# A change to a kernel

A Trainium2 kernel in raw Bass. Each change is traced through the code before it is run; then its result is given, and at the end why.

## The inputs

From the reference program:

~~~python
kernel_name = 'mk_vit_tower_cls_d1_tok_img768_r4_720362'
~~~

The reference program's inputs, by name, type and shape:

~~~text
x: float32 [16, 3, 96, 96]
cls_tok: float32 [1, 1, 192]
L0_tok_W_emb: float32 [768, 192]
L0_tok_b_emb: float32 [192]
L0_tok_pos_embedding: float32 [1, 37, 192]
L0_tok_cls_token: float32 [1, 1, 192]
L0_attn_qkv_w: float32 [576, 192]
L0_attn_out_w: float32 [192, 192]
L0_attn_anchor_q: float32 [1, 12, 192]
L0_attn_w_local: float32 []
L0_attn_w_stride: float32 []
L0_attn_w_global: float32 []
L0_ffn_Wg: float32 [192, 8]
L0_ffn_W1: float32 [8, 192, 768]
L0_ffn_b1: float32 [8, 768]
L0_ffn_W2: float32 [8, 768, 192]
L0_ffn_b2: float32 [8, 192]
~~~

## The kernel

This version passes the check below. Parts that the changes do not touch are left out, as marked.

~~~python
from contextlib import ExitStack
import numpy as np
import concourse.bass as bass
from concourse import mybir
F32 = mybir.dt.float32
F32R = mybir.dt.float32r
I32 = mybir.dt.int32
U32 = mybir.dt.uint32
ALU = mybir.AluOpType
ACT = mybir.ActivationFunctionType
AX = mybir.AxisListType
IMAGES = 16
CH, SIDE, PATCH = 3, 96, 16
GRID = SIDE // PATCH
D = 192
SEQ = GRID * GRID + 2
TOK = IMAGES * SEQ
PER = 3
GTOK = PER * SEQ
GROUPS = -(-IMAGES // PER)
HALF = D // 2
HEADS, HD = 12, 16
HH = HEADS // 2
ANCH = 12
HA = HH * ANCH
WIN, STRIDE = 12, 3
NH2 = TOK // 2
KS = 4
KCH = CH * PATCH * PATCH // 128
E, DF = 8, 768
FCH = DF // 128
TOP = 2
SLOTS = 128
REGION = -(-TOK // SLOTS)
TILES = (TOP * TOK - E) // SLOTS + E
EMPTY = E * REGION
ROW = D + 2
PASS = DF // 2
AHEAD = 4
POOL_W1 = 3
NS = 6
EPS_LN = 1e-5
EPS_DEN = 1e-6
ROWS = IMAGES * GRID
def group(g):
    n = min(PER, IMAGES - PER * g)
    return g * GTOK, n * SEQ, n
CONSTS = {
# ... lines 49 to 62 left out
OFF = {}
# ... lines 64 to 67 left out
CONST_COLS = _at
def constants():
    c = np.zeros((128, CONST_COLS), np.float32)
    def put(name, a):
        p, n = CONSTS[name]
        c[:p, OFF[name]:OFF[name] + n] = a.reshape(p, n)
# ... lines 74 to 97 left out
def build(nc, x, cls_tok, w_emb, b_emb, pos_emb, cls0, qkv_w, out_w, anchor_q, w_loc, w_str, w_glo,
          wg, w1, b1, w2, b2, consts, out):
    sent = nc.dram_tensor("sent", (EMPTY + 1, SLOTS, ROW), F32).ap()
    sums = nc.dram_tensor("sums", (TOK + SLOTS, D), F32).ap()
    with ExitStack() as ctx:
        def pool(stack):
            def sb(name, shape, dt=F32):
                return stack.enter_context(nc.sbuf_tensor(name, shape, dt))
            return sb
        def sem(name):
            return ctx.enter_context(nc.semaphore(name))
        ps = [ctx.enter_context(nc.psum_tensor(f"ps{i}", [128, 512], F32)) for i in range(8)]
        sb = pool(ctx)
# ... lines 111 to 113 left out
        mv = sb("mv", [GTOK, GROUPS, 2])
        rstd = sb("rstd", [GTOK, GROUPS])
        epsv = sb("epsv", [GTOK, 1])
        ones = sb("ones", [GTOK, 128])
        row = sb("row", [GTOK, GROUPS, TOP, ROW])
        blank = sb("blank", [SLOTS, ROW])
        wgs = sb("wgs", [HALF, 2, E])
        b2s = sb("b2s", [E, D])
        x2T = sb("x2T", [HALF, 2, 2, GTOK])
        comb = sb("comb", [GTOK, GROUPS, E])
        pair = sb("pair", [GTOK, GROUPS, TOP, E])
        rank = sb("rank", [GTOK, E])
        cmpa = sb("cmpa", [GTOK, E, E])
        cmpb = sb("cmpb", [GTOK, E, E])
        sel = sb("sel", [GTOK, GROUPS, TOP, E])
        both = sb("both", [GTOK, GROUPS, E])
        run = sb("run", [GTOK, GROUPS + 1, E])
        pick = sb("pick", [GTOK, TOP, E])
        best = sb("best", [GTOK, GROUPS, TOP])
        place = sb("place", [GTOK, TOP])
        index = sb("index", [GTOK, GROUPS, TOP], U32)
        diff = sb("diff", [GTOK, GROUPS, 3])
        w1s = sb("w1s", [HALF + 1, E, 2, DF])
        w2_ahead = ctx.enter_context(ExitStack())
        pool(w2_ahead)("w2_ahead", [128, AHEAD, FCH, D])
        attn = ExitStack()
        sb = pool(attn)
        wT = sb("wT", [HALF, 2, 3 * D])
        woT = sb("woT", [HALF, 2, D])
        aqT = sb("aqT", [HA, 2, HH, HD])
        aq = sb("aq", [HALF, 2, HA])
        aqs = sb("aqs", [GTOK, D])
        wv = sb("wv", [GTOK, 4])
        wvn = sb("wvn", [GTOK, 4])
        anc = [sb(f"anc{i}", [HA, 2, HD]) for i in range(4)]
        hbase = sb("hbase", [GTOK, D])
        ktok = sb("ktok", [GTOK + 1, KS, D])
        XW = PER * (GTOK + SEQ)
# ... lines 152 to 154 left out
        sb = pool(emb)
# ... lines 156 to 165 left out
        sb = pool(attn)
# ... lines 167 to 172 left out
        kT = sb("kT", [HALF, 3, 2, GTOK])
        ksum = sb("ksum", [HALF, GROUPS, 2, PER])
        prod = sb("prod", [GTOK, 3, D])
        den = sb("den", [GTOK, 3, HEADS])
        qsc = sb("qsc", [GTOK, 2, 3, D])
        reca = sb("reca", [HA, 2, 2, PER])
        qgT = sb("qgT", [HALF, 2, 2, GTOK])
        qas = sb("qas", [HA, 2, 2, GTOK])
        qlb = sb("qlb", [HALF, 2, 2, HH, GTOK])
        kvb = sb("kvb", [HALF, 2, 2, 2 * PER, HALF])
        at = sb("at", [GTOK, 2, HEADS, GTOK])
        oT = sb("oT", [HALF, 2, 2, GTOK])
        attn.close()
        w2_ahead.close()
        moe = ctx.enter_context(ExitStack())
        sb = pool(moe)
        w2s = sb("w2s", [128, E, FCH, D])
        w1hi = sb("w1hi", [HALF + 1, E, 2, DF], F32R)
        cT = sb("cT", [E, TOK])
        first = sb("first", [GTOK, GROUPS, D])
        full = sb("full", [1, E, REGION])
# ... lines 194 to 203 left out
        def const(name):
            p, n = CONSTS[name]
            return cst[:p, OFF[name]:OFF[name] + n]
# ... lines 207 to 213 left out
        before = const("before")
# ... lines 215 to 219 left out
        w1_in, w2_in, sent_blank, sent_in, sums_in, out_done = (
            sem(n) for n in ("w1_in", "w2_in", "sent_blank", "sent_in", "sums_in", "out_done"))
        added = sem("added")
        xs_in = [sem(f"xs_in{i}") for i in range(NS)]
        pe_wt, pe_xt, pe_emb, pe_xht, pe_qk, pe_v, pe_kt, pe_kb, pe_qt, pe_qa, pe_qg = (
            sem("pe_" + n) for n in ("wt", "xt", "emb", "xht", "qk", "v", "kt", "kb", "qt", "qa", "qg"))
        pe_kv, pe_sc, pe_o, pe_p, pe_x2t, pe_lg, pe_ct, pe_h, pe_y, pe_b2 = (
            sem("pe_" + n) for n in ("kv", "sc", "o", "p", "x2t", "lg", "ct", "h", "y", "b2"))
# ... lines 228 to 231 left out
        dv_min, dv_f, dv_ks, dv_kb, dv_da, dv_q, dv_qa, dv_kv, dv_at, dv_h2, dv_x2 = (
            sem("dv_" + n) for n in ("min", "f", "ks", "kb", "da", "q", "qa", "kv", "at", "h2", "x2"))
# ... lines 234 to 237 left out
        ac_exp, ac_v, ac_kt, ac_qlb, ac_qx, ac_gt, ac_qg, ac_o, ac_x2t, ac_whi, ac_ex, ac_ct = (
            sem("ac_" + n) for n in ("exp", "v", "kt", "qlb", "qx", "gt", "qg", "o", "x2t", "whi", "ex", "ct"))
        ac_xhi, ac_hid, ac_ht, ac_y = (sem("ac_" + n) for n in ("xhi", "hid", "ht", "y"))
        gp = sem("gp")
        gp_sel, gp_eps, gp_zero, gp_base, gp_anc, gp_one, gp_att, gp_vx, gp_v, gp_blank, gp_row, gp_wlo = (
            sem("gp_" + n) for n in ("sel", "eps", "zero", "base", "anc", "one", "att", "vx", "v", "blank", "row", "wlo"))
        block = ctx.enter_context(nc.Block())
        def patches_of(wh, k):
            return xT[:, k, :].rearrange("p (b s) -> p b s", s=SEQ)[:, :, 2:SEQ].rearrange(
                "p b (i w) -> p w i b", w=GRID)[:, 3 * wh:3 * wh + 3]
        def turned(u):
            return ps[u % 4][:, 0:3 * ROWS].rearrange("p (w i b) -> p w i b", w=3, b=IMAGES)
        def own_columns(g, kind, imgs):
            return qx[:, g % 2, kind].rearrange("p i (b x) -> p i b x", x=GTOK + SEQ)[:, :, 0:imgs, 0:SEQ]
        def by_image(bank, n, imgs):
            return bank.rearrange("p (i t) -> p i t", i=2)[:, :, 0:n].rearrange("p i (b s) -> p i b s", s=SEQ)
        w1lo = w1s[:].bitcast(F32R)
        def embedding_over(engine):
            engine.wait_ge(pe_emb, GROUPS)
            engine.wait_ge(pe_xht, GROUPS)
        def attention_over(engine):
            engine.wait_ge(pe_p, GROUPS)
            engine.wait_ge(dv_h2, GROUPS)
            engine.wait_ge(ac_o, GROUPS)
        @block.sync
        def _(sp):
            for i in range(GRID):
                sp.dma_start(ximg[i * IMAGES:(i + 1) * IMAGES].rearrange("p c y w -> p c (y w)"),
                             x.rearrange("b c (i y) w -> i b c (y w)", y=PATCH)[i]).then_inc(x_in, 16)
            sp.dma_start(wemb[:], w_emb.rearrange("(k p) c -> p k c", p=128)).then_inc(wemb_in, 16)
            sp.wait_ge(gp_zero, 2)
            sp.dma_start(posa[0:1, :], cls_tok.rearrange("a b d -> (a b) d")).then_inc(pos_in, 16)
            sp.dma_start(posa[1:SEQ, :], pos_emb[0]).then_inc(pos_in, 16)
            sp.dma_start(posb[1:2, :], cls0.rearrange("a b d -> (a b) d")).then_inc(pos_in, 16)
            sp.dma_start(posb[2:SEQ, :], b_emb.partition_broadcast(SEQ - 2)).then_inc(pos_in, 16)
            sp.dma_start(outw[:], out_w.rearrange("(r p) c -> p r c", p=HALF)).then_inc(outw_in, 16)
            sp.dma_start(wgs[:], wg.rearrange("(i p) e -> p i e", p=HALF)).then_inc(wg_in, 16)
            sp.dma_start(b2s[:], b2).then_inc(wg_in, 16)
            sp.wait_ge(x_in, 16 * GRID)
            sp.wait_ge(wemb_in, 16)
            for e in range(E):
                sp.dma_start(w1s[0:HALF, e], w1[e].rearrange("(i p) f -> p i f", p=HALF)).then_inc(w1_in, 16)
            sp.dma_start(w1s[HALF:HALF + 1, :, 1, :], b1.unsqueeze(0)).then_inc(w1_in, 16)
            sp.wait_ge(gp_blank, 1)
            sp.dma_start(sent.rearrange("r p c -> p r c"),
                         blank[:].unsqueeze(1).broadcast_to([SLOTS, EMPTY + 1, ROW])).then_inc(sent_blank, 16)
            sp.dma_start(sums[TOK:], blank[:, 0:D]).then_inc(sums_in, 16)
            def load_w2(e):
                sp.dma_start(w2s[:, e], w2[e].rearrange("(k p) c -> p k c", p=128)).then_inc(w2_in, 16)
            for e in range(AHEAD):
                load_w2(e)
            attention_over(sp)
            for e in range(AHEAD, E):
                load_w2(e)
            sp.wait_ge(dv_tab, 1)
            sp.wait_ge(sent_in, 16 * TOP * GROUPS)
            def load_tile(j):
                place_of = sp.value_load(tab[0:1, 1, j:j + 1], min_val=0, max_val=EMPTY)
                sp.dma_start(xs[:, j % NS, :], sent[bass.ds(place_of, 1)].rearrange("r p c -> p (r c)")).then_inc(xs_in[j % NS], 16)
            for j in range(NS):
                load_tile(j)
            for g in range(GROUPS):
                t0, n, _ = group(g)
                sp.wait_ge(dv_first, g + 1)
                sp.dma_start(sums[t0:t0 + n, :], first[0:n, g, :]).then_inc(sums_in, 16)
            for j in range(NS, TILES):
                sp.wait_ge(pe_tx, j - NS + 1)
                sp.wait_ge(added, 16 * (j - NS + 1))
                load_tile(j)
            sp.wait_ge(added, 16 * TILES)
            flat = out.rearrange("b s d -> (b s) d")
            sp.dma_start(flat.rearrange("(q r) c -> q (r c)", q=IMAGES),
                         sums[0:TOK].rearrange("(q r) c -> q (r c)", q=IMAGES)).then_inc(out_done, 16)
            sp.wait_ge(out_done, 16)
        @block.tensor
        def _(pe):
# ... lines 314 to 359 left out
            def xhat_turn(g):
                t0, n, _ = group(g)
                pe.wait_ge(dv_xh, g + 1)
                if g >= 2:
                    pe.wait_ge(ac_xht, g - 1)
                for i in range(2):
                    last = pe.transpose(ps[g % 2][0:HALF, i * GTOK:i * GTOK + n],
                                        xn[0:n, g, i * HALF:(i + 1) * HALF], ident[0:n, 0:n])
                last.then_inc(pe_xht, 1)
# ... lines 369 to 379 left out
            def project_qkv(g):
                t0, n, _ = group(g)
                if g == 0:
                    pe.wait_ge(ac_xht, GROUPS)
                if g >= 2:
                    pe.wait_ge(ac_qx, g - 1)
                elif g == 1:
                    pe.wait_ge(dv_f, 1)
                if g >= 1:
                    pe.wait_ge(ac_kt, g)
                for i in range(2):
                    last = pe.matmul(ps[2][0:n, 0:2 * D], xhT[:, i, t0:t0 + n], wT[:, i, 0:2 * D],
                                     start=(i == 0), stop=(i == 1))
                last.then_inc(pe_qk, 1)
                for i in range(2):
                    last = pe.matmul(ps[3][0:n, 0:D], xhT[:, i, t0:t0 + n], wT[:, i, 2 * D:3 * D],
                                     start=(i == 0), stop=(i == 1))
                last.then_inc(pe_v, 1)
            def project_out(g):
                t0, n, _ = group(g)
                pe.wait_ge(ac_o, g + 1)
                pe.wait_ge(ac_qg, min(g + 2, GROUPS))
                for i in range(2):
                    last = pe.matmul(ps[0][0:n, 0:D], oT[:, g % 2, i, 0:n], woT[:, i, :], start=(i == 0), stop=(i == 1))
                last.then_inc(pe_p, 1)
            def outputs(g, i):
                t0, n, imgs = group(g)
# ... lines 407 to 409 left out
                pe.wait_ge(gp_vx, HH * (g + 1))
                pe.wait_ge(ac_qg, g + 1)
                if g >= 1:
                    pe.wait_ge(ac_o, g)
                o = ps[7][0:HALF, i * GTOK:i * GTOK + w]
                for hh in range(HH):
# ... lines 416 to 422 left out
                if i == 1:
                    last.then_inc(pe_o, 1)
            def key_sums(g):
                t0, n, _ = group(g)
                pe.wait_ge(dv_f, g + 1)
                if g >= 1:
                    pe.wait_ge(dv_kb, g)
                pe.matmul(ps[4][0:n, 0:D], band[:, 0:n], ktok[:, g % KS, :], start=True, stop=True)
                pe.matmul(ps[4][0:n, D:2 * D], strided[0:n, 0:n], ktok[0:n, g % KS, :], start=True, stop=True).then_inc(pe_kb, 1)
            def turn_keys(g):
                t0, n, _ = group(g)
                pe.wait_ge(ac_v, g + 1)
                for i in range(2):
                    last = pe.transpose(ps[3][0:HALF, i * GTOK:i * GTOK + n], ktok[0:n, g % KS, i * HALF:(i + 1) * HALF],
                                        ident[0:n, 0:n])
                last.then_inc(pe_kt, 1)
            def turn_queries(g):
                t0, n, imgs = group(g)
                pe.wait_ge(dv_q, g + 1)
                pe.wait_ge(dv_f, min(g + 2, GROUPS))
                for kind in range(2):
                    for i in range(2):
                        c = (2 * kind + i) * GTOK
                        last = pe.transpose(ps[2][0:HALF, c:c + n], qsc[0:n, g % 2, kind, i * HALF:(i + 1) * HALF],
                                            ident[0:n, 0:n])
                last.then_inc(pe_qt, 1)
                if g >= 4:
                    pe.wait_ge(dv_cl, g - 3)
                for i in range(2):
                    last = pe.transpose(ps[1][0:HALF, i * GTOK:i * GTOK + n], qsc[0:n, g % 2, 2, i * HALF:(i + 1) * HALF],
                                        ident[0:n, 0:n])
                last.then_inc(pe_qt, 1)
            def through_anchors(g):
                t0, n, imgs = group(g)
                pe.wait_ge(ac_gt, g + 1)
                pe.wait_ge(dv_ks, g + 1)
                if g >= 2:
                    pe.wait_ge(dv_h2, g - 1)
                for i in range(2):
                    pe.matmul(ps[0][0:HA, i * GTOK:i * GTOK + n], aq[:, i, :], qgT[:, g % 2, i, 0:n],
                              start=True, stop=True)
                for i in range(2):
                    last = pe.matmul(ps[0][0:HA, 256 + i * PER:256 + i * PER + imgs], aq[:, i, :], ksum[:, g, i, 0:imgs],
                                     start=True, stop=True)
                last.then_inc(pe_qa, 1)
            def keys_values(g, m):
                t0, n, imgs = group(g)
                i, kind = m // 2, m % 2
                pe.wait_ge(gp_v, 2 * g + i + 1)
                if 4 * g + m >= 1:
                    pe.wait_ge(dv_kv, 4 * g + m)
                pe.matmul(ps[5][0:HALF, 0:imgs * HALF], ktok[0:n, g % KS, i * HALF:(i + 1) * HALF],
                          vm[0:n, g % 2, i, kind * PER:kind * PER + imgs, :],
                          start=True, stop=True).then_inc(pe_kv, 1)
            def scores(g, m):
                t0, n, _ = group(g)
                i = m // 2
                pe.wait_ge(ac_kt, g + 1)
                pe.wait_ge(ac_qlb, g + 1)
                if 4 * g + m >= 1:
                    pe.wait_ge(dv_at, 4 * g + m)
                pe.matmul(ps[6][0:n, 0:3 * n], kT[:, g % 3, i, 0:n],
                          qlb[:, g % 2, i, 3 * (m % 2):3 * (m % 2) + 3, 0:n],
                          start=True, stop=True).then_inc(pe_sc, 1)
            def from_anchors(g):
                t0, n, _ = group(g)
                pe.wait_ge(dv_qa, 2 * (g + 1))
                for i in range(2):
                    last = pe.matmul(ps[0][0:HALF, i * GTOK:i * GTOK + n], aqT[:, i].rearrange("p h d -> p (h d)"),
                                     qas[:, g % 2, i, 0:n], start=True, stop=True)
                last.then_inc(pe_qg, 1)
            def x2_turn(g):
                t0, n, _ = group(g)
                pe.wait_ge(dv_x2, g + 1)
                pe.wait_ge(ac_gt, min(g + 4, GROUPS))
                if g >= 1:
                    pe.wait_ge(dv_cl, g)
                for i in range(2):
                    last = pe.transpose(ps[1][0:HALF, i * GTOK:i * GTOK + n],
                                        row[0:n, g, 0, i * HALF:(i + 1) * HALF], ident[0:n, 0:n])
                last.then_inc(pe_x2t, 1)
            def logits(g):
                t0, n, _ = group(g)
                pe.wait_ge(ac_x2t, g + 1)
                for i in range(2):
                    last = pe.matmul(ps[1][0:n, 256:256 + E], x2T[:, g % 2, i, 0:n], wgs[:, i, :],
                                     start=(i == 0), stop=(i == 1))
                if g == 0:
                    last.then_inc(pe_lg, 1)
                else:
                    places(g - 1)
            def places(g):
                t0, n, _ = group(g)
                if g == GROUPS - 1:
                    pe.wait_ge(dv_cl, GROUPS)
                pe.wait_ge(dv_both, 2 * g + 2)
                pe.matmul(ps[1][0:n, 256 + E:256 + 2 * E], before[0:n, 0:n], both[0:n, g, :], start=True, stop=False)
                pe.matmul(ps[1][0:n, 256 + E:256 + 2 * E], ones[:, 0:n], run[:, g, :],
                          start=False, stop=True).then_inc(pe_lg, 1)
            pe.wait_ge(wg_in, 32)
            for t in range(GROUPS + 5):
                if 0 <= t - 3 < GROUPS:
                    through_anchors(t - 3)
                for m in range(4):
                    if 0 <= t - 3 < GROUPS:
                        keys_values(t - 3, m)
                        scores(t - 3, m)
                    if m == 1 and 0 <= t - 2 < GROUPS:
                        turn_queries(t - 2)
                    if m < 2 and 0 <= t - 4 < GROUPS:
                        outputs(t - 4, m)
                    if m == 1 and 0 <= t - 5 < GROUPS:
                        x2_turn(t - 5)
                    if m == 2:
                        if 0 <= t - 3 < GROUPS:
                            from_anchors(t - 3)
                        if 0 <= t - 1 < GROUPS:
                            key_sums(t - 1)
                            turn_keys(t - 1)
                        if 0 <= t - 5 < GROUPS:
                            logits(t - 5)
                if t < GROUPS:
                    project_qkv(t)
                if 0 <= t - 4 < GROUPS:
                    project_out(t - 4)
            places(GROUPS - 1)
            pe.matmul(ps[0][0:1, 0:E], ones[:, 0:1], run[:, GROUPS, :], start=True, stop=True).then_inc(pe_cnt, 1)
            pe.wait_ge(dv_c, GROUPS)
            for g in range(GROUPS):
                t0, n, _ = group(g)
                last = pe.transpose(ps[4 + g // 4][0:E, (g % 4) * GTOK:(g % 4) * GTOK + n], comb[0:n, g, :], ident[0:n, 0:n])
            last.then_inc(pe_ct, 1)
            pe.wait_ge(ac_ct, 2)
            for g in range(GROUPS):
# ... lines 557 to 559 left out
            def turn_tokens(j):
                pe.wait_ge(xs_in[j % NS], 16 * (j // NS + 1))
                if j >= 2:
                    pe.wait_ge(dv_xlo, j - 1)
                for i in range(2):
                    last = pe.transpose(ps[j % 2][0:HALF, i * SLOTS:(i + 1) * SLOTS],
                                        xs[:, j % NS, i * HALF:(i + 1) * HALF], ident)
                last.then_inc(pe_tx, 1)
# ... lines 568 to 582 left out
            def turn_hidden(j):
                if j >= 1:
                    pe.wait_ge(ac_ht, j)
                    pe.wait_ge(dv_ht, j)
                for c in range(2):
                    pe.wait_ge(dv_hid if c else ac_hid, j + 1)
                    for k in range(3):
                        last = pe.transpose(ps[4 + c][:, k * 128:(k + 1) * 128],
                                            hid[:, (3 * c + k) * 128:(3 * c + k + 1) * 128], ident)
                    last.then_inc(pe_th, 1)
            def answers(j, expert):
                if j >= 2:
                    pe.wait_ge(ac_y, j - 1)
                pe.wait_ge(ac_ht, j + 1)
                pe.wait_ge(dv_ht, j + 1)
                for k in range(FCH):
                    last = pe.matmul(ps[6 + j % 2][:, 0:D], hidT[:, k, :],
                                     w2s[:, bass.ds(expert, 1), k, :].rearrange("p e c -> p (e c)"),
                                     start=(k == 0), stop=(k == FCH - 1))
                last.then_inc(pe_y, 1)
            pe.wait_ge(dv_tab, 1)
            turn_tokens(0)
            turn_tokens(1)
            pe.wait_ge(ac_whi, E)
            pe.wait_ge(dv_wlo, E - POOL_W1)
            pe.wait_ge(gp_wlo, POOL_W1)
            pe.wait_ge(w1_in, 16 * (E + 1))
            experts = {}
            for j in range(TILES + 1):
# ... lines 612 to 625 left out
        def _(ve):
            links = [0]
            def link(ins):
                links[0] += 1
                ins.then_inc(dv, 1)
                ve.wait_ge(dv, links[0])
            ve.wait_ge(wv_in, 48)
            link(ve.tensor_reduce(wv[:, 3:4], wv[:, 0:3], AX.X, ALU.max))
            ve.tensor_scalar(wvn[:, 0:3], wv[:, 0:3], wv[:, 3:4], None, ALU.subtract).then_inc(dv_wv, 1)
            ve.wait_ge(ac_w, 1)
            link(ve.tensor_reduce(wv[:, 3:4], wv[:, 0:3], AX.X, ALU.add))
# ... lines 637 to 650 left out
            def moments(g, n, src):
                link(ve.bn_stats(stats[0:n, g, :], src))
                ve.bn_aggr(mv[0:n, g, :], stats[0:n, g, :]).then_inc(dv_var, 1)
            def normalise(g, n, src, dst, layer):
                ve.wait_ge(ac_root, GROUPS * layer + g + 1)
                link(ve.reciprocal(rstd[0:n, g:g + 1], rstd[0:n, g:g + 1]))
                return ve.tensor_scalar(dst, src, mv[0:n, g, 0:1], rstd[0:n, g:g + 1],
                                        ALU.subtract, ALU.mult)
# ... lines 659 to 669 left out
            def features(g):
                t0, n, _ = group(g)
                src = ps[2][0:n, 0:2 * D]
                ve.wait_ge(pe_qk, g + 1)
                if g >= 1:
                    ve.wait_ge(ac_exp, g)
                ve.tensor_scalar(qkmin[0:n, :], src, 0.0, None, ALU.min).then_inc(dv_min, 1)
                ve.wait_ge(ac_exp, g + 1)
                if g >= 2:
                    ve.wait_ge(dv_q, g - 1)
                if g >= KS:
                    ve.wait_ge(pe_kv, 4 * (g - KS + 1))
                link(ve.scalar_tensor_tensor(qtok[0:n, g % 2, :], src[:, 0:D], 0.0, qkexp[0:n, 0:D], ALU.max, ALU.add))
                ve.scalar_tensor_tensor(ktok[0:n, g % KS, :], src[:, D:2 * D], 0.0, qkexp[0:n, D:2 * D],
                                        ALU.max, ALU.add).then_inc(dv_f, 1)
            def scaled_queries(g):
                t0, n, _ = group(g)
                ve.tensor_tensor(prod[0:n, 2, :], qtok[0:n, g % 2, :], aqs[0:n, :], ALU.mult).then_inc(dv, 1)
                links[0] += 1
                ve.wait_ge(pe_kb, g + 1)
                ve.tensor_tensor(prod[0:n, 0:2, :], ps[4][0:n, 0:2 * D].rearrange("p (a c) -> p a c", a=2),
                                 qtok[0:n, g % 2, :].unsqueeze(1).broadcast_to([n, 2, D]), ALU.mult).then_inc(dv_kb, 1)
                ve.wait_ge(dv, links[0])
                ve.wait_ge(dv_kb, g + 1)
                link(ve.tensor_reduce(den[0:n], prod[0:n].rearrange("p a (h d) -> p a h d", d=HD), AX.X, ALU.add))
                link(ve.tensor_scalar(den[0:n], den[0:n], EPS_DEN, None, ALU.max))
                link(ve.reciprocal(den[0:n], den[0:n]))
                link(ve.tensor_tensor(den[0:n], den[0:n], wvn[0:n, 0:3].unsqueeze(2).broadcast_to([n, 3, HEADS]), ALU.mult))
                if g >= 2:
                    ve.wait_ge(pe_qt, 2 * (g - 1))
                ve.tensor_tensor(qsc[0:n, g % 2].rearrange("p a (h d) -> p a h d", d=HD),
                                 qtok[0:n, g % 2, :].rearrange("p (h d) -> p h d", d=HD).unsqueeze(1).broadcast_to([n, 3, HEADS, HD]),
                                 den[0:n].unsqueeze(3).broadcast_to([n, 3, HEADS, HD]), ALU.mult).then_inc(dv_q, 1)
            def image_key_sums(g):
                t0, n, imgs = group(g)
                ve.wait_ge(ac_kt, g + 1)
                ve.tensor_reduce(ksum[:, g, :, 0:imgs], kT[:, g % 3, :, 0:n].rearrange("p i (b s) -> p i b s", s=SEQ),
                                 AX.X, ALU.add).then_inc(dv_ks, 1)
            def over_anchors(g):
                t0, n, imgs = group(g)
                r = reca[:, g % 2, :, 0:imgs]
                ve.wait_ge(pe_qa, g + 1)
                link(ve.tensor_scalar(r, ps[0][0:HA, 256:256 + 2 * PER].rearrange("p (i b) -> p i b", i=2)[:, :, 0:imgs],
                                      EPS_DEN, None, ALU.max))
                link(ve.reciprocal(r, r))
                if g >= 2:
                    ve.wait_ge(pe_qg, g - 1)
                for i in range(2):
                    ve.tensor_tensor(qas[:, g % 2, i, 0:n].rearrange("p (b s) -> p b s", s=SEQ),
                                     ps[0][0:HA, i * GTOK:i * GTOK + n].rearrange("p (b s) -> p b s", s=SEQ),
                                     r[:, i, :].unsqueeze(2).broadcast_to([HA, imgs, SEQ]), ALU.mult).then_inc(dv_qa, 1)
            def own_blocks(g, m):
                t0, n, imgs = group(g)
                if g >= 2:
                    ve.wait_ge(pe_o, g - 1)
                ve.wait_ge(pe_kv, 4 * g + m + 1)
                i, kind = m // 2, m % 2
                ve.tensor_tensor(kvb[:, g % 2, i, kind * PER:kind * PER + imgs, :],
                                 ps[5][0:HALF, 0:imgs * HALF].rearrange("p (b c) -> p b c", c=HALF),
                                 blk.unsqueeze(1).broadcast_to([HALF, imgs, HALF]), ALU.mult).then_inc(dv_kv, 1)
            def windows(g, m):
                t0, n, _ = group(g)
                ve.wait_ge(pe_sc, 4 * g + m + 1)
                ve.tensor_tensor(at[0:n, g % 2, 3 * m:3 * m + 3, 0:n],
                                 ps[6][0:n, 0:3 * n].rearrange("p (a s) -> p a s", a=3),
                                 band[0:n, 0:n].unsqueeze(1).broadcast_to([n, 3, n]), ALU.mult).then_inc(dv_at, 1)
            def residual(g):
                t0, n, _ = group(g)
                ve.wait_ge(pe_p, g + 1)
                ve.tensor_tensor(h[0:n, g, :], ps[0][0:n, 0:D], h[0:n, g, :], ALU.add).then_inc(dv_h2, 1)
                ve.wait_ge(dv_h2, g + 1)
                moments(g, n, h[0:n, g, :])
            def take_logits(g):
                if g < GROUPS:
                    t0, n, _ = group(g)
                    ve.wait_ge(pe_lg, g + 1)
                    ins = ve.tensor_copy(pair[0:n, g, 0, :], ps[1][0:n, 256:256 + E])
                if g >= 1:
                    if g < GROUPS:
                        link(ins)
                    n1 = group(g - 1)[1]
                    ve.wait_ge(pe_lg, g + 1)
                    ins = ve.tensor_tensor(pair[0:n1, g - 1, 1, :], ps[1][0:n1, 256 + E:256 + 2 * E],
                                           const("region")[0:n1, :], ALU.add)
                ins.then_inc(dv_cl, 1)
            def route(g):
                ve.wait_ge(dv_cl, g + 1)
                if g < GROUPS:
                    t0, n, _ = group(g)
                    mine = pair[0:n, g, 0, :].unsqueeze(2).broadcast_to([n, E, E])
                    other = pair[0:n, g, 0, :].unsqueeze(1).broadcast_to([n, E, E])
                    link(ve.tensor_tensor(cmpa[0:n], other, mine, ALU.is_equal))
                    link(ve.tensor_tensor(cmpb[0:n], cmpa[0:n], tri[0:n].rearrange("p (a b) -> p a b", a=E), ALU.mult))
                    link(ve.tensor_tensor(cmpa[0:n], other, mine, ALU.is_gt))
                    link(ve.tensor_tensor(cmpb[0:n], cmpb[0:n], cmpa[0:n], ALU.add))
                    link(ve.tensor_reduce(rank[0:n], cmpb[0:n], AX.X, ALU.add))
                    ve.tensor_scalar(both[0:n, g, :], rank[0:n], float(TOP), None, ALU.is_lt).then_inc(dv_both, 1)
                    for k in range(TOP):
                        link(ve.tensor_scalar(sel[0:n, g, k, :], rank[0:n], float(k), None, ALU.is_equal))
                    ve.wait_ge(dv_both, 2 * g + 1)
                    ve.tensor_tensor(run[:, g + 1, :], run[:, g, :], both[:, g, :], ALU.add).then_inc(dv_both, 1)
                    ve.wait_ge(dv_both, 2 * g + 2)
                    link(ve.tensor_tensor(pick[0:n], sel[0:n, g], pair[0:n, g, 0:1, :].broadcast_to([n, TOP, E]), ALU.mult))
                    link(ve.tensor_reduce(best[0:n, g, :], pick[0:n], AX.X, ALU.add))
                    ve.tensor_tensor(diff[0:n, g, 0:1], best[0:n, g, 1:2], best[0:n, g, 0:1], ALU.subtract).then_inc(dv_diff, 1)
                    ve.wait_ge(dv_diff, g + 1)
                if g >= 1:
                    send(g - 1)
# ... lines 778 to 794 left out
            ve.wait_ge(gp_sel, 2)
            ve.wait_ge(consts_in, 16)
            ve.wait_ge(gp_att, 1)
            embedding_over(ve)
            for t in range(GROUPS + 5):
                for m in range(4):
                    if 0 <= t - 3 < GROUPS:
                        own_blocks(t - 3, m)
                        windows(t - 3, m)
                        if m == 0:
                            over_anchors(t - 3)
                if 0 <= t - 5 < GROUPS:
                    take_logits(t - 5)
                if 0 <= t - 1 < GROUPS:
                    scaled_queries(t - 1)
                    image_key_sums(t - 1)
                if t < GROUPS:
                    features(t)
                if 0 <= t - 4 < GROUPS:
                    residual(t - 4)
                if 0 <= t - 5 < GROUPS:
                    route(t - 5)
                if 0 <= t - 4 < GROUPS:
                    g = t - 4
                    n = group(g)[1]
                    normalise(g, n, h[0:n, g, :], row[0:n, g, 0, 0:D], 1).then_inc(dv_x2, 1)
            take_logits(GROUPS)
            route(GROUPS)
            ve.wait_ge(pe_cnt, 1)
            attention_over(ve)
            count, start, end, rest = (tiles[:, k, :] for k in range(4))
            link(ve.tensor_tensor(full[:], ps[0][0:1, 0:E].unsqueeze(2).broadcast_to([1, E, REGION]),
                                  const("full").rearrange("p (e r) -> p e r", e=E), ALU.is_gt))
            link(ve.tensor_reduce(count, full[:], AX.X, ALU.add))
            link(ve.tensor_tensor(ge[:, 0, 0:E, :], count.unsqueeze(1).broadcast_to([1, E, E]),
# ... lines 830 to 844 left out
            for e in range(E - POOL_W1):
                ve.wait_ge(ac_whi, POOL_W1 + e + 1)
                e += POOL_W1
                ve.tensor_tensor(w1lo[:, e], w1s[:, e], w1hi[:, e].bitcast(F32), ALU.subtract).then_inc(dv_wlo, 1)
            def tokens_low(j):
                ve.wait_ge(ac_xhi, j + 1)
                if j >= 2:
                    ve.wait_ge(pe_h, 2 * (j - 1))
                ve.tensor_tensor(xlo[0:HALF, j % 2], ps[j % 2][0:HALF, 0:2 * SLOTS].rearrange("p (i t) -> p i t", i=2),
                                 xhi[0:HALF, j % 2].bitcast(F32), ALU.subtract).then_inc(dv_xlo, 1)
            tokens_low(0)
            tokens_low(1)
# ... lines 857 to 873 left out
        def _(ac):
# ... lines 875 to 886 left out
            for w in (1, 3):
                ac.activation(xr[:, w], ximg[:, :, :, w * PATCH:(w + 1) * PATCH].rearrange("p c y x -> p (c y) x"),
                              ACT.Copy).then_inc(ac_xr, 1)
            ac.wait_ge(gp_zero, 1)
            for u in range(1, 2 * KCH, 2):
                wh, k = u // KCH, u % KCH
                ac.wait_ge(pe_xt, u + 1)
                ac.activation(patches_of(wh, k), turned(u), ACT.Copy).then_inc(ac_xt, 1)
            for m in range(4):
                i, r3 = m // 2, m % 2
                ac.wait_ge(pe_wt, m + 1)
                ac.activation(wT[:, i, 288 * r3:288 * (r3 + 1)], ps[4 + m][0:HALF, 0:288], ACT.Copy).then_inc(ac_wt, 1)
            ac.wait_ge(pe_wt, 5)
            ac.activation(woT[:].rearrange("p i c -> p (i c)"), ps[4][0:HALF, 0:2 * D], ACT.Copy).then_inc(ac_wt, 1)
            ac.wait_ge(pe_wt, 6)
            ac.activation(aq[:].rearrange("p i c -> p (i c)"), ps[5][0:HALF, 0:2 * HA], ACT.Copy).then_inc(ac_wt, 1)
            ac.activation(hbase[:], ps[5][0:GTOK, 192:192 + D], ACT.Copy).then_inc(ac_base, 1)
            ac.wait_ge(pe_wt, 7)
            ac.activation(aqs[:], ps[6][0:GTOK, 0:D], ACT.Copy).then_inc(ac_wt, 1)
            ac.wait_ge(gp_eps, 1)
            def root(g, layer):
                t0, n, _ = group(g)
                ac.wait_ge(dv_var, GROUPS * layer + g + 1)
                ac.activation(rstd[0:n, g:g + 1], mv[0:n, g, 1:2], ACT.Sqrt, bias=epsv[0:n, :]).then_inc(ac_root, 1)
            for g in range(GROUPS + 1):
# ... lines 912 to 918 left out
                ac.activation(xhT[:, :, t0:t0 + n],
                              ps[g % 2][0:HALF, 0:2 * GTOK].rearrange("p (i t) -> p i t", i=2)[:, :, 0:n],
                              ACT.Copy).then_inc(ac_xht, 1)
            def heads_out(g):
                t0, n, _ = group(g)
                ac.wait_ge(pe_o, g + 1)
                if g >= 2:
                    ac.wait_ge(pe_p, g - 1)
                ac.activation(oT[:, g % 2, :, 0:n],
                              ps[7][0:HALF, 0:2 * GTOK].rearrange("p (i t) -> p i t", i=2)[:, :, 0:n], ACT.Copy).then_inc(ac_o, 1)
            def spread(g):
                t0, n, imgs = group(g)
                ac.wait_ge(pe_qt, 2 * g + 1)
                if g >= 2:
                    ac.wait_ge(pe_sc, 4 * (g - 1))
                for i in range(2):
                    for hh in range(HH):
                        ins = ac.activation(qlb[:, g % 2, i, hh, 0:n], ps[2][0:HALF, i * GTOK:i * GTOK + n], ACT.Copy,
                                            scale=blk[:, hh * HD:hh * HD + 1])
                ins.then_inc(ac_qlb, 1)
                if g >= 2:
                    ac.wait_ge(pe_o, g - 1)
                ac.activation(own_columns(g, 0, imgs), by_image(ps[2][0:HALF, 2 * GTOK:4 * GTOK], n, imgs), ACT.Copy).then_inc(ac_qx, 1)
                ac.wait_ge(pe_qt, 2 * g + 2)
                if g >= 2:
                    ac.wait_ge(pe_qa, g - 1)
                ac.activation(qgT[:, g % 2, :, 0:n],
                              ps[1][0:HALF, 0:2 * GTOK].rearrange("p (i t) -> p i t", i=2)[:, :, 0:n], ACT.Copy).then_inc(ac_gt, 1)
            def weight(g):
                t0, n, _ = group(g)
                ac.wait_ge(dv_diff, g + 1)
                ac.activation(diff[0:n, g, 1:2], diff[0:n, g, 0:1], ACT.Exp).then_inc(ac_ex, 1)
            def x2_out(g):
                t0, n, _ = group(g)
                ac.wait_ge(pe_x2t, g + 1)
                if g >= 2:
                    ac.wait_ge(pe_lg, g - 1)
                ac.activation(x2T[:, g % 2, :, 0:n],
                              ps[1][0:HALF, 0:2 * GTOK].rearrange("p (i t) -> p i t", i=2)[:, :, 0:n],
                              ACT.Copy).then_inc(ac_x2t, 1)
            ac.wait_ge(gp_att, 2)
            embedding_over(ac)
            def weights_high(e):
                ac.activation(w1hi[:, e], w1s[:, e], ACT.Copy).then_inc(ac_whi, 1)
            for t in range(GROUPS + 5):
                if 0 <= t - 2 < GROUPS:
                    spread(t - 2)
                if 0 <= t - 4 < GROUPS:
                    heads_out(t - 4)
                if 0 <= t - 5 < GROUPS:
                    x2_out(t - 5)
                if 0 <= t - 3 < GROUPS:
                    g = t - 3
                    t0, n, imgs = group(g)
                    ac.wait_ge(pe_qg, g + 1)
                    if g >= 2:
                        ac.wait_ge(pe_o, g - 1)
                    ac.activation(own_columns(g, 1, imgs), by_image(ps[0][0:HALF, 0:2 * GTOK], n, imgs), ACT.Copy).then_inc(ac_qg, 1)
                if 0 <= t - 1 < GROUPS:
                    t0, n, _ = group(t - 1)
                    ac.wait_ge(pe_kt, t)
                    if t - 1 >= 3:
                        ac.wait_ge(pe_sc, 4 * (t - 3))
                    ac.activation(kT[:, (t - 1) % 3, :, 0:n],
                                  ps[3][0:HALF, 0:2 * GTOK].rearrange("p (i t) -> p i t", i=2)[:, :, 0:n], ACT.Copy).then_inc(ac_kt, 1)
                if t < GROUPS:
                    t0, n, _ = group(t)
                    ac.wait_ge(dv_min, t + 1)
                    if t >= 1:
                        ac.wait_ge(dv_f, t)
                    ac.activation(qkexp[0:n, :], qkmin[0:n, :], ACT.Exp).then_inc(ac_exp, 1)
                    ac.wait_ge(pe_v, t + 1)
                    if t >= 3:
                        ac.wait_ge(gp_vx, HH * (t - 2))
                    ac.activation(vtok[0:n, t % 3, :], ps[3][0:n, 0:D], ACT.Copy).then_inc(ac_v, 1)
                if 0 <= t - 6 < GROUPS:
                    weight(t - 6)
                if 0 <= t - 4 < GROUPS:
                    root(t - 4, 1)
                if t == GROUPS + 4:
                    for e in range(2):
                        weights_high(2 + e)
                if t == GROUPS + 3:
                    attention_over(ac)
                    ac.wait_ge(w1_in, 16 * (E + 1))
                    ac.wait_ge(gp_zero, 3)
                    for e in range(2):
                        weights_high(e)
            weight(GROUPS - 1)
            for c in range(2):
                lo, hi = 4 * c * GTOK, (4 * GTOK, TOK)[c]
                ac.wait_ge(pe_ct, 1)
                ac.activation(cT[:, lo:hi], ps[4 + c][0:E, 0:hi - lo], ACT.Copy).then_inc(ac_ct, 1)
            for e in range(4, E):
                weights_high(e)
            def tokens_high(j):
                ac.wait_ge(pe_tx, j + 1)
                if j >= 2:
                    ac.wait_ge(pe_h, 2 * (j - 1))
                ac.activation(xhi[0:HALF, j % 2], ps[j % 2][0:HALF, 0:2 * SLOTS].rearrange("p (i t) -> p i t", i=2),
                              ACT.Copy).then_inc(ac_xhi, 1)
            def weigh(j):
                ac.wait_ge(pe_y, j + 1)
                if j >= 2:
                    ac.wait_ge(added, 16 * (j - 1))
                ac.activation(ys[:, j % 2, :], ps[6 + j % 2][:, 0:D], ACT.Copy,
                              scale=xs[:, j % NS, D:D + 1]).then_inc(ac_y, 1)
            tokens_high(0)
            tokens_high(1)
            for j in range(TILES):
# ... lines 1029 to 1037 left out
                if j >= 1:
                    ac.wait_ge(pe_y, j)
                ac.activation(hidT[:, 0:3, :].rearrange("p k t -> p (k t)"), ps[4][:, 0:PASS], ACT.Copy).then_inc(ac_ht, 1)
            weigh(TILES - 1)
        @block.gpsimd
        def _(po):
            counts = {}
            def link(ins, signal=gp):
                counts[id(signal)] = counts.get(id(signal), 0) + 1
                ins.then_inc(signal, 1)
                po.wait_ge(signal, counts[id(signal)])
# ... lines 1049 to 1059 left out
            link(po.tensor_copy(blank[:, D + 1:ROW].bitcast(U32), const("number")[:, GROUPS:GROUPS + 1]), gp_blank)
            link(po.memset(qx[:], 0.0), gp_att)
            link(po.memset(both[:], 0.0), gp_sel)
            link(po.memset(run[:, 0, :], 0.0), gp_sel)
            link(po.memset(w1s[HALF:HALF + 1, :, 0, :], 0.0), gp_zero)
            def copy_row(g):
                n = group(g)[1]
                po.wait_ge(dv_x2, g + 1)
                link(po.tensor_copy(row[0:n, g, 1, 0:D], row[0:n, g, 0, 0:D]), gp_row)
            def scatter(g):
                n = group(g)[1]
                po.wait_ge(dv_row, g + 1)
                for k in range(TOP):
                    po.indirect_dma_start(sent.rearrange("r p c -> (r p) c"),
                                          bass.IndirectOffsetOnAxis(ap=index[0:n, g, k:k + 1], axis=0),
                                          row[0:n, g, k, :], None).then_inc(sent_in, 16)
            embedding_over(po)
            link(po.memset(vexp[:], 0.0), gp_att)
            for g in range(GROUPS):
# ... lines 1079 to 1088 left out
                if g >= 2:
                    po.wait_ge(pe_o, g - 1)
                for hh in range(HH):
                    link(po.tensor_copy(
                        vexp[0:n, g % 2].rearrange("p (i a) c -> p i a c", i=2)[:, :, hh, hh * HD:(hh + 1) * HD],
                        vtok[0:n, g % 3].rearrange("p (i c) -> p i c", i=2)[:, :, hh * HD:(hh + 1) * HD]), gp_vx)
            po.wait_ge(sent_blank, 16)
            for g in range(GROUPS - 4, GROUPS + 2):
                if g < GROUPS:
                    copy_row(g)
                if g >= GROUPS - 1:
                    for e in ((0,), (1,), (2,))[g - GROUPS + 1]:
                        po.wait_ge(ac_whi, e + 1)
                        link(po.tensor_tensor(w1lo[:, e], w1s[:, e], w1hi[:, e].bitcast(F32), ALU.subtract), gp_wlo)
                scatter(g - 2)
            po.wait_ge(sums_in, 16 * (GROUPS + 1))
            for j in range(TILES):
                po.wait_ge(ac_y, j + 1)
                if j >= 1:
                    po.wait_ge(added, 16 * j)
                po.indirect_dma_start(sums, bass.IndirectOffsetOnAxis(ap=xs[:, j % NS, D + 1:ROW].bitcast(U32), axis=0),
                                      ys[:, j % 2, :], None, compute_op=ALU.add).then_inc(added, 16)
            po.wait_ge(added, 16 * TILES)
_INS = ["x", "cls_tok", "L0_tok_W_emb", "L0_tok_b_emb", "L0_tok_pos_embedding", "L0_tok_cls_token",
        "L0_attn_qkv_w", "L0_attn_out_w", "L0_attn_anchor_q", "L0_attn_w_local", "L0_attn_w_stride",
        "L0_attn_w_global", "L0_ffn_Wg", "L0_ffn_W1", "L0_ffn_b1", "L0_ffn_W2", "L0_ffn_b2"]
def kernel(**inputs):
# ... lines 1116 to 1119 left out
    for name in _INS:
        a = np.ascontiguousarray(inputs[name])
        arrays[f"in_{name}"] = a
        args.append(nc.dram_tensor(f"in_{name}", a.shape, mybir.dt.from_np(a.dtype), kind="ExternalInput").ap())
    arrays["in_constants"] = constants()
    args.append(nc.dram_tensor("in_constants", (128, CONST_COLS), F32, kind="ExternalInput").ap())
    args.append(nc.dram_tensor("out", (IMAGES, SEQ, D), F32, kind="ExternalOutput").ap())
# ... lines 1127 to 1130 left out
~~~

## The check

Each version is built for the chip and then run in the instruction-level simulator with its race detector on. The run must end, and the outputs must be finite and agree with the reference within bounds. A version can fail by a data race, a semaphore race, a deadlock, NaN or inf, wrong values, a read of memory that it has not written, or a refusal by the build. The simulator fills memory that was never written with NaN and refuses most reads of bytes that still belong to an earlier tile. The race detector takes semaphore waits and drains, with what follows from them, as order. Queue order serves between TensorE's matmuls and transposes, except in the row-tile case below; on another engine it does not order a compute instruction's write after an earlier compute instruction's read, whatever the distance. It also counts as data races, when nothing orders them, two engines on one PSUM bank and 32-partition quadrant, reads included; two matmuls from different row tiles of one tiling mode into one bank and quadrant; and two Pool instructions in which different Q7 cores both read or both write the same 16 partitions, the cores being counted from each operand's start partition. A wait on an engine's compute instruction covers its earlier compute instructions. Most reads of SBUF or PSUM bytes last written under another tensor's name are refused, padding included.

## Change 1, to the kernel above

~~~diff
--- before.py
+++ after.py
@@ -120,6 +120,8 @@
         wgs = sb("wgs", [HALF, 2, E])
         b2s = sb("b2s", [E, D])
         x2T = sb("x2T", [HALF, 2, 2, GTOK])
+        woT = sb("woT", [HALF, 2, D])
+        oT = sb("oT", [HALF, 2, 2, GTOK])
         comb = sb("comb", [GTOK, GROUPS, E])
         pair = sb("pair", [GTOK, GROUPS, TOP, E])
         rank = sb("rank", [GTOK, E])
@@ -139,7 +141,6 @@
         attn = ExitStack()
         sb = pool(attn)
         wT = sb("wT", [HALF, 2, 3 * D])
-        woT = sb("woT", [HALF, 2, D])
         aqT = sb("aqT", [HA, 2, HH, HD])
         aq = sb("aq", [HALF, 2, HA])
         aqs = sb("aqs", [GTOK, D])
@@ -181,7 +182,6 @@
         qlb = sb("qlb", [HALF, 2, 2, HH, GTOK])
         kvb = sb("kvb", [HALF, 2, 2, 2 * PER, HALF])
         at = sb("at", [GTOK, 2, HEADS, GTOK])
-        oT = sb("oT", [HALF, 2, 2, GTOK])
         attn.close()
         w2_ahead.close()
         moe = ctx.enter_context(ExitStack())
@@ -256,9 +256,7 @@
             engine.wait_ge(pe_emb, GROUPS)
             engine.wait_ge(pe_xht, GROUPS)
         def attention_over(engine):
-            engine.wait_ge(pe_p, GROUPS)
-            engine.wait_ge(dv_h2, GROUPS)
-            engine.wait_ge(ac_o, GROUPS)
+            engine.wait_ge(pe_o, GROUPS)
         @block.sync
         def _(sp):
             for i in range(GRID):
@@ -456,6 +454,8 @@
                 t0, n, imgs = group(g)
                 pe.wait_ge(ac_gt, g + 1)
                 pe.wait_ge(dv_ks, g + 1)
+                if g >= 1:
+                    pe.wait_ge(ac_qg, g)
                 if g >= 2:
                     pe.wait_ge(dv_h2, g - 1)
                 for i in range(2):
@@ -527,6 +527,9 @@
                     if 0 <= t - 3 < GROUPS:
                         keys_values(t - 3, m)
                         scores(t - 3, m)
+                    if m == 0 and 0 <= t - 1 < GROUPS:
+                        key_sums(t - 1)
+                        turn_keys(t - 1)
                     if m == 1 and 0 <= t - 2 < GROUPS:
                         turn_queries(t - 2)
                     if m < 2 and 0 <= t - 4 < GROUPS:
@@ -536,15 +539,12 @@
                     if m == 2:
                         if 0 <= t - 3 < GROUPS:
                             from_anchors(t - 3)
-                        if 0 <= t - 1 < GROUPS:
-                            key_sums(t - 1)
-                            turn_keys(t - 1)
                         if 0 <= t - 5 < GROUPS:
                             logits(t - 5)
+                if 0 <= t - 4 < GROUPS:
+                    project_out(t - 4)
                 if t < GROUPS:
                     project_qkv(t)
-                if 0 <= t - 4 < GROUPS:
-                    project_out(t - 4)
             places(GROUPS - 1)
             pe.matmul(ps[0][0:1, 0:E], ones[:, 0:1], run[:, GROUPS, :], start=True, stop=True).then_inc(pe_cnt, 1)
             pe.wait_ge(dv_c, GROUPS)
@@ -801,23 +801,25 @@
                     if 0 <= t - 3 < GROUPS:
                         own_blocks(t - 3, m)
                         windows(t - 3, m)
-                        if m == 0:
+                    if m == 0:
+                        if 0 <= t - 3 < GROUPS:
                             over_anchors(t - 3)
-                if 0 <= t - 5 < GROUPS:
-                    take_logits(t - 5)
-                if 0 <= t - 1 < GROUPS:
-                    scaled_queries(t - 1)
-                    image_key_sums(t - 1)
-                if t < GROUPS:
-                    features(t)
+                        if 0 <= t - 5 < GROUPS:
+                            g = t - 5
+                            n = group(g)[1]
+                            normalise(g, n, h[0:n, g, :], row[0:n, g, 0, 0:D], 1).then_inc(dv_x2, 1)
+                        if 0 <= t - 1 < GROUPS:
+                            scaled_queries(t - 1)
+                            image_key_sums(t - 1)
+                    if m == 1 and 0 <= t - 6 < GROUPS:
+                        route(t - 6)
                 if 0 <= t - 4 < GROUPS:
                     residual(t - 4)
                 if 0 <= t - 5 < GROUPS:
-                    route(t - 5)
-                if 0 <= t - 4 < GROUPS:
-                    g = t - 4
-                    n = group(g)[1]
-                    normalise(g, n, h[0:n, g, :], row[0:n, g, 0, 0:D], 1).then_inc(dv_x2, 1)
+                    take_logits(t - 5)
+                if t < GROUPS:
+                    features(t)
+            route(GROUPS - 1)
             take_logits(GROUPS)
             route(GROUPS)
             ve.wait_ge(pe_cnt, 1)
@@ -961,10 +963,22 @@
             def weights_high(e):
                 ac.activation(w1hi[:, e], w1s[:, e], ACT.Copy).then_inc(ac_whi, 1)
             for t in range(GROUPS + 5):
+                if 0 <= t - 1 < GROUPS:
+                    t0, n, _ = group(t - 1)
+                    ac.wait_ge(pe_kt, t)
+                    if t - 1 >= 3:
+                        ac.wait_ge(pe_sc, 4 * (t - 3))
+                    ac.activation(kT[:, (t - 1) % 3, :, 0:n],
+                                  ps[3][0:HALF, 0:2 * GTOK].rearrange("p (i t) -> p i t", i=2)[:, :, 0:n], ACT.Copy).then_inc(ac_kt, 1)
                 if 0 <= t - 2 < GROUPS:
                     spread(t - 2)
                 if 0 <= t - 4 < GROUPS:
                     heads_out(t - 4)
+                if t == GROUPS + 3:
+                    attention_over(ac)
+                    ac.wait_ge(w1_in, 16 * (E + 1))
+                    ac.wait_ge(gp_zero, 3)
+                    weights_high(0)
                 if 0 <= t - 5 < GROUPS:
                     x2_out(t - 5)
                 if 0 <= t - 3 < GROUPS:
@@ -974,13 +988,8 @@
                     if g >= 2:
                         ac.wait_ge(pe_o, g - 1)
                     ac.activation(own_columns(g, 1, imgs), by_image(ps[0][0:HALF, 0:2 * GTOK], n, imgs), ACT.Copy).then_inc(ac_qg, 1)
-                if 0 <= t - 1 < GROUPS:
-                    t0, n, _ = group(t - 1)
-                    ac.wait_ge(pe_kt, t)
-                    if t - 1 >= 3:
-                        ac.wait_ge(pe_sc, 4 * (t - 3))
-                    ac.activation(kT[:, (t - 1) % 3, :, 0:n],
-                                  ps[3][0:HALF, 0:2 * GTOK].rearrange("p (i t) -> p i t", i=2)[:, :, 0:n], ACT.Copy).then_inc(ac_kt, 1)
+                if 0 <= t - 6 < GROUPS:
+                    weight(t - 6)
                 if t < GROUPS:
                     t0, n, _ = group(t)
                     ac.wait_ge(dv_min, t + 1)
@@ -991,26 +1000,17 @@
                     if t >= 3:
                         ac.wait_ge(gp_vx, HH * (t - 2))
                     ac.activation(vtok[0:n, t % 3, :], ps[3][0:n, 0:D], ACT.Copy).then_inc(ac_v, 1)
-                if 0 <= t - 6 < GROUPS:
-                    weight(t - 6)
                 if 0 <= t - 4 < GROUPS:
                     root(t - 4, 1)
-                if t == GROUPS + 4:
-                    for e in range(2):
-                        weights_high(2 + e)
-                if t == GROUPS + 3:
-                    attention_over(ac)
-                    ac.wait_ge(w1_in, 16 * (E + 1))
-                    ac.wait_ge(gp_zero, 3)
-                    for e in range(2):
-                        weights_high(e)
+                if t >= GROUPS + 3:
+                    weights_high(t - GROUPS - 2)
             weight(GROUPS - 1)
+            for e in range(3, E):
+                weights_high(e)
             for c in range(2):
                 lo, hi = 4 * c * GTOK, (4 * GTOK, TOK)[c]
                 ac.wait_ge(pe_ct, 1)
                 ac.activation(cT[:, lo:hi], ps[4 + c][0:E, 0:hi - lo], ACT.Copy).then_inc(ac_ct, 1)
-            for e in range(4, E):
-                weights_high(e)
             def tokens_high(j):
                 ac.wait_ge(pe_tx, j + 1)
                 if j >= 2:
@@ -1066,6 +1066,9 @@
                 n = group(g)[1]
                 po.wait_ge(dv_x2, g + 1)
                 link(po.tensor_copy(row[0:n, g, 1, 0:D], row[0:n, g, 0, 0:D]), gp_row)
+            def weights_low(e):
+                po.wait_ge(ac_whi, e + 1)
+                link(po.tensor_tensor(w1lo[:, e], w1s[:, e], w1hi[:, e].bitcast(F32), ALU.subtract), gp_wlo)
             def scatter(g):
                 n = group(g)[1]
                 po.wait_ge(dv_row, g + 1)
@@ -1096,11 +1099,11 @@
             for g in range(GROUPS - 4, GROUPS + 2):
                 if g < GROUPS:
                     copy_row(g)
-                if g >= GROUPS - 1:
-                    for e in ((0,), (1,), (2,))[g - GROUPS + 1]:
-                        po.wait_ge(ac_whi, e + 1)
-                        link(po.tensor_tensor(w1lo[:, e], w1s[:, e], w1hi[:, e].bitcast(F32), ALU.subtract), gp_wlo)
+                if g == GROUPS:
+                    weights_low(0)
+                    weights_low(1)
                 scatter(g - 2)
+            weights_low(2)
             po.wait_ge(sums_in, 16 * (GROUPS + 1))
             for j in range(TILES):
                 po.wait_ge(ac_y, j + 1)
~~~

### Trace

1. The diff, hunk by hunk.
 - `woT` and `oT` move from `attn` to the permanent allocations, ahead of `w1s`.
 - `attention_over` shrinks to `wait_ge(pe_o, GROUPS)`.
 - `through_anchors` gains `ac_qg >= g` (bank ps[0]).
 - PE: `key_sums`/`turn_keys` go from m=2 to m=0 (ps[4], ps[3]); `project_out` goes ahead of `project_qkv`.
 - DVE: `normalise(t-5)`, `scaled_queries` and `image_key_sums` move to m=0, and `route(t-6)` to m=1. The tail becomes `residual`, `take_logits`, `features`, with an extra `route(GROUPS-1)` after the loop.
 - ACT: the kT copy comes first, `weights_high` is spread out, `weight(t-6)` is earlier, and the cT copies follow all the `weights_high`.
 - Pool: `weights_low` helper; experts 0 and 1 at g=6, expert 2 after the loop.

2. Constants: GROUPS = 6, SEQ = 38, GTOK = 114; group 5 has n = 38. The loops run t = 0..10.

3. Space. `woT` is 2*192*4 = 1536 B and `oT` is 2*2*114*4 = 1824 B. The attention peak only exchanges them; the later phase grows by 3360 B. Its printed large pieces are w2s 36864, w1hi 49152, w1s 49152, row 9312, first 4608 and cT 2432. Hidden sizes prevent a full total, and the growth is small. `w2_ahead` and `w2s` still start at one address, after the permanent part, so the early `load_w2(0..3)` stays inside the 18432 reserved bytes.

4. Does `pe_o >= 6` free the attention memory? `pe_o` reaches 6 in `outputs(5,1)`, PE t=9. Ahead of it PE waits `gp_vx >= 36` and `ac_qg >= 6`. The remaining waits for `at` and `kvb` would be in the hidden lines 407 to 409. Even without those, `scores(5,3)` waits `dv_at >= 23`, and the passing code must order the last `windows(5,3)` and `own_blocks(5,3)` before `outputs(5)` reads them.
 - Later PE work: `project_out(5)` reads `oT` and `woT`, now permanent. `x2_turn`, `logits` and `places` read row, x2T, wgs, both and run, all permanent.
 - Later ACT work: `heads_out(5)` writes `oT`, permanent; `weight` and `root` use diff, rstd and mv.
 - Later DVE work: `residual(5)` uses h and stats, whose declarations are hidden. Under the old code `moments(5)` and `normalise(5)` ran after the `dv_h2` increment that released the memory, and those lines were not ordered before it; so h and stats already had to lie outside `attn`.
 - Pool: its last attention access is gp_vx 36.
 The three users (sp, ac, ve) are therefore ordered through PE.

5. ps[0], with its owners in turn. `through_anchors(1)` at t=4 would overwrite the result of `from_anchors(0)`, read by ACT for qx; `ac_qg >= 1` orders it. For g=2 (t=5), `dv_h2 >= 1` covers `residual(0)` reading `project_out(0)`. `project_out(t-4)` waits `ac_qg >= t-2`, which is the copy of `from_anchors(t-3)`. At t=9 no `through_anchors` runs: could `project_out(5)` overwrite the bank while `residual(4)` reads it? `x2_turn(4)`, earlier at t=9, waits `dv_x2 >= 5`. That comes from `normalise(4)` at DVE t=9, after `residual(4)` and its waits at t=8. Ordered. The pe_cnt matmul follows `dv_cl >= 6` in `places(5)`, and `take_logits(5)` at DVE t=10 comes after `residual(5)`.

6. ps[2], ps[3], ps[4]. `turn_keys(t-1)` waits `ac_v >= t`, so ps[3] has been read. `project_qkv(t)` waits `ac_kt >= t` and, for ps[2], `ac_qx >= t-1`, the spread of t-2. `turn_queries(t-2)` waits `dv_f >= t`. `key_sums(t-1)` waits `dv_kb >= t-1`. The removal from m=2 took no wait away.

7. ps[1]. `turn_queries(4)` at t=6 waits `dv_cl >= 1`, given by `take_logits(0)` at DVE t=5. `x2_turn(t-5)` waits `ac_gt >= min(t-1,6)` and `dv_cl >= t-5`, so both readers are done. `logits` waits `ac_x2t`. At t=10, `x2_turn(5)` needs dv_cl 5, from `take_logits(4)` at t=9. No overlap of banks.

8. Deadlock, middle trip t=7. PE starts with `through_anchors(4)`: ac_gt 5 (ACT t=6), dv_ks 5 (DVE t=6), ac_qg 4 (ACT t=6), dv_h2 3 (t=6). Then the kv/scores m=0. DVE m=0 meets pe_kv, pe_sc and pe_qa. `normalise(2)` meets ac_root 9, from root(2,1) at ACT t=6. PE m=1 runs x2_turn(2) on dv_x2 3. DVE m=1 runs route(1) on dv_cl 2, from t=6. PE m=2 runs from_anchors(4), then logits(2) with places(1) on dv_both 4, from that route. ACT meets pe_qt, pe_o 4, pe_x2t 3, pe_qg 5, then `weight(1)` on dv_diff 2, also from that route. `project_out(3)` meets ac_o 4 and ac_qg 5. `residual(3)` and `take_logits(2)` follow. No cycle.

9. First trips. At t=1 PE `key_sums(0)` needs dv_f 1, given at DVE t=0. pe_kb 1 frees `scaled_queries(0)`, pe_kt 1 frees the first ACT copy, and ac_kt 1 frees `image_key_sums(0)` and `project_qkv(1)`. At t=3 kT slot 2 is first written. At t=4 slot 0 is reused under `pe_sc >= 4`; that also covers the DVE sum, since `through_anchors(0)` had waited dv_ks 1.

10. DVE reuse. den of `scaled_queries(g)` is read by the unlinked qsc write; `features`' link in the same trip covers it before the next den write. qtok is protected by `dv_q >= g-1`, ktok by `pe_kv >= 4*(g-3)`. In `route`, each write of cmpa, cmpb, rank and pick follows linked readers. The three route calls end as routes 4 (t=10), 5, 6: `places(5)` needs dv_both 12, from route(5), which precedes `take_logits(6)`.

11. Tail. `weights_high` runs 0 and 1 at t=9, 2 at t=10, then 3..7: each once, in the order that `ac_whi` counts. Pool waits 1, 2 and 3; DVE waits 4..8. At ACT t=9 the added waits need pe_o 6, already required by `heads_out(5)`, plus early DMAs and gp_zero. Pool `copy_row(5)` needs dv_x2 6 (DVE t=10), after `scatter(2)`, whose `send(2)` is in route(3) at t=9. `scatter(3)` needs route(4) at t=10. `weights_low(0)` and `weights_low(1)` precede `scatter(4)` and depend only on ACT t=9. `send` is hidden; if it waits on weights and row copies, `send(4)` in route(5) finds weight(4) (ACT t=10) and copy_row(4), after `scatter(1)`. The copies of rows 0 and 1 lie in hidden Pool lines; their sources now come at DVE t=5 and 6, and gp_v for groups 4 and 5 is needed only at PE t=7 and 8, which leaves room.

12. PE still waits `ac_ct >= 2` after pe_ct. The seven earlier `weights_high` need nothing from PE beyond pe_o, so the later cT copies close no cycle.

13. Weighing. The riskiest new access is `weights_high(0)` writing `w1hi` over attention memory while `project_out(5)` and `residual(5)` are still open. It is closed by `oT`/`woT` being permanent and by `engine.wait_ge(pe_o, GROUPS)` behind the waits in `outputs`. The residual doubt lies in hidden declarations and `send`. The forecast is a pass.

Verdict before the run: it passes the check (chance of passing: 87 in 100).

### Result

The version passed the check.

## Why change 1 passed

A near version failed with a data race:

~~~text
PsumBankConflict: PSUM bank conflict (core 0): Activation READ(ps0) and the earlier PE WRITE(ps0) both use PSUM bank 0, partitions 0-31, and nothing orders them: the earlier instruction is PE instruction #161 and engine Activation is only synchronized with PE instructions through #154.
Prior Instruction I-631 :  PE Matmult wait:S[dv_ks]>=2 out=[dt.float32@ps0_set:[[512, 72], [1, 114]]] in=[dt.float32@qgT_set+228:[[456, 96], [1, 114]], dt.float32@aq_set:[[144, 96], [1, 72]]] start_tensor_calc=True stop_tensor_calc=True tile_size=(128, 128) tile_position=(0, 0) 
[cut]
~~~

From that version to this one:

~~~diff
--- before.py
+++ after.py
@@ -455,4 +455,6 @@
                 pe.wait_ge(ac_gt, g + 1)
                 pe.wait_ge(dv_ks, g + 1)
+                if g >= 1:
+                    pe.wait_ge(ac_qg, g)
                 if g >= 2:
                     pe.wait_ge(dv_h2, g - 1)
~~~

The delicate place is PSUM bank 0 between `from_anchors(0)` and `through_anchors(1)`. `from_anchors(0)` writes `ps[0]` at t=3; ACT copies it into `qx` and increments `ac_qg`. At t=4 `through_anchors(1)` writes the bank again.

In the kernel before the change, ACT made that copy ahead of its kT copy of the same trip. So `project_qkv(3)`, with `pe.wait_ge(ac_kt, g)`, put the `ac_qg` copy before all PE work of t=4. Change 1 moves the kT copy to the top of ACT's trip, and `ac_kt >= 3` no longer says anything about that copy. The other waits do not help: `ac_gt >= 2` comes from `spread(1)`, ahead of the copy, and `dv_ks >= 2` from DVE at t=2. No `project_out` runs at t=3; from t=4 its `ac_qg` wait covers the next trip.

The added `if g >= 1: pe.wait_ge(ac_qg, g)` closes it. Without it the run reported a conflict on ps0 between an ACT read and a PE matmul carrying `wait:S[dv_ks]>=2`, which is `through_anchors(1)`. The read is likely the `own_columns(g, 1, imgs)` copy for group 0, since the message names only the bank. The rule, one engine at a time per bank and quadrant, is in the message and in the Trainium skill's PSUM page.

The trace in hindsight. Step 5 decided it: it named `through_anchors(1)` at t=4 against ACT's read of `from_anchors(0)`, closed by `ac_qg >= 1`.

Step 8 is false in "dv_ks 5 (DVE t=6)": `image_key_sums(4)` runs at DVE t=5. Step 12 is false in "The seven earlier `weights_high`": all eight run before the cT copies, 0 and 1 at t=9, 2 at t=10, 3 to 7 after the loop. Neither slip affects the argument.

Step 4 leaned on left-out lines 407 to 409 and hidden declarations of `h` and `stats`, step 3 on a partial space sum, and step 11 on the hidden `send`. The pass settles these for the build and simulator; no chip was run.

To carry over. When a copy is moved ahead of another on one engine, list every wait on the moved copy's semaphore and ask which earlier work it used to cover. Check the first trips separately, since a later stage's wait that covers the middle trips may not have started.
